# A change to a kernel

A Trainium2 kernel in raw Bass. Each change is traced through the code before it is run; then its result is given, and at the end why.

## The inputs

From the reference program:

~~~python
kernel_name = 'mk_recurrent_d1_jaxref_r8_cbadb0'
_drawn_inputs = setup_inputs
def setup_inputs(seed: int=0):
    np.random.seed(seed)
    _w = jnp.asarray
    def _L0_attn_setup():
        import jax, jax.numpy as jnp
        import numpy as np
        import math
        D_MODEL = 128
        D_QUERY = 64
        key = jax.random.key(seed)
        k1, k2, k3, k4 = jax.random.split(key, 4)
        X = jax.random.normal(k1, (4, 512, D_MODEL), dtype=jnp.float32)
        Wq = jax.random.normal(k2, (D_MODEL, D_QUERY), dtype=jnp.float32) * (1.0 / math.sqrt(D_MODEL))
        Wk = jax.random.normal(k3, (D_MODEL, D_QUERY), dtype=jnp.float32) * (1.0 / math.sqrt(D_MODEL))
        Wv = jax.random.normal(k4, (D_MODEL, D_MODEL), dtype=jnp.float32) * (1.0 / math.sqrt(D_MODEL))
        return {'X': X, 'Wq': Wq, 'Wk': Wk, 'Wv': Wv}
    _L0_attn_in = _L0_attn_setup()
    def _L0_ffn_setup():
        import jax, jax.numpy as jnp
        import numpy as np
        D = 128
        H = 512
        E = 8
        B, N = (2, 256)
        key = jax.random.key(seed)
        ks = jax.random.split(key, 5)
        x = jax.random.normal(ks[0], (B, N, D), dtype=jnp.float32)
        W1 = jax.random.normal(ks[1], (E, D, H), dtype=jnp.float32) / np.sqrt(D)
        W2 = jax.random.normal(ks[2], (E, H, D), dtype=jnp.float32) / np.sqrt(H)
        Wg = jax.random.normal(ks[3], (D, E), dtype=jnp.float32) / np.sqrt(D)
        bg = jax.random.normal(ks[4], (E,), dtype=jnp.float32) * 0.01
        return {'x': x, 'W1': W1, 'W2': W2, 'Wg': Wg, 'bg': bg}
    _L0_ffn_in = _L0_ffn_setup()
    _d = {'L0_attn_X': _L0_attn_in['X'], 'L0_attn_Wq': _L0_attn_in['Wq'], 'L0_attn_Wk': _L0_attn_in['Wk'], 'L0_attn_Wv': _L0_attn_in['Wv'], 'L0_ffn_W1': _L0_ffn_in['W1'], 'L0_ffn_W2': _L0_ffn_in['W2'], 'L0_ffn_Wg': _L0_ffn_in['Wg'], 'L0_ffn_bg': _L0_ffn_in['bg']}
    _x0 = _d['L0_attn_X']
    _d['L0_attn_X'] = jax.random.normal(jax.random.fold_in(jax.random.key(seed), 1), (32, 256, 128), dtype=_x0.dtype)
    del _x0
    return _d
def setup_inputs(seed=0):
    import zlib
    import numpy as np
    out = dict(_drawn_inputs(seed))
    spreads = {}
    factors = {'L0_ffn_bg': 6.415}
    for name, (base, spread) in spreads.items():
        noise = np.random.default_rng([zlib.crc32(name.encode()), seed]).standard_normal(out[name].shape)
        drawn = base * np.exp(spread * noise) if base else spread * noise
        out[name] = jnp.asarray(drawn.astype(out[name].dtype))
    for name, factor in factors.items():
        out[name] = (out[name] * factor).astype(out[name].dtype)
    return out
~~~

## The kernel

This version passes the check below.

~~~python
from contextlib import ExitStack
import concourse.bass as bass
from concourse import mybir
P = 128
ALU = mybir.AluOpType
ACT = mybir.ActivationFunctionType
F32 = mybir.dt.float32
F16 = mybir.dt.float16
I32 = mybir.dt.int32
AX = mybir.AxisListType
EPS = 1e-5
BIG = 3.0e38
XN_SCALE = 1024.0
W_TOP = 16384.0
def pipeline(eng, count, unroll, warm, stages):
    last = count + max(lag for lag, _ in stages)
    lo = -(-warm // unroll) * unroll
    turns = max(0, (count - lo) // unroll)
    hi = lo + turns * unroll
    def peeled(s):
        for lag, step in stages:
            k = s - lag
            if 0 <= k < count:
                step(k, k // unroll, k % unroll, k)
    for s in range(min(lo, last) if turns else last):
        peeled(s)
    if turns:
        with eng.Fori(0, turns) as t:
            for j in range(unroll):
                for lag, step in stages:
                    k = lo + j - lag
                    step(t * unroll + k, t + k // unroll, k % unroll, k)
        for s in range(hi, last):
            peeled(s)
def routed_block(nc, X, Wq, Wk, Wv, W1, W2, Wg, bg, out):
    B, T, D = X.shape
    DQ = Wq.shape[1]
    E, _, H = W1.shape
    TOKENS = B * T
    NT = TOKENS // P
    TB = T // P
    GROUP = 4
    NG = NT // GROUP
    HC = H // P
    SLOTS = NT + E - 1
    NPAD = SLOTS - NT
    ROW = 3 * D + 1
    VW = D + E
    assert D == P and TB == 2 and H == 4 * P
    x_tiles = X.rearrange("b (h p) d -> p (b h) d", p=P)
    out_rows = out.rearrange("b t d -> (b t) d")
    w1_dram = W1.rearrange("e d h -> d e h")
    w2_dram = W2.rearrange("e (c p) d -> p (e c) d", p=P)
    bg_row = bg.rearrange("(o e) -> o e", o=1)
    buf = nc.dram_tensor("sorted_rows", (SLOTS * P, ROW), F32, kind="Internal").ap()
    ctx = ExitStack()
    with ctx:
        def sb(name, shape, dt=F32):
            return ctx.enter_context(nc.sbuf_tensor(name, shape, dt))
        def sem(name):
            return ctx.enter_context(nc.semaphore(name))
        x_all = sb("x_all", [P, NT * D])
        xn_all = sb("xn_all", [P, NT * D])
        xnT_all = sb("xnT_all", [P, NT * P])
        v_all = sb("v_all", [P, NT * VW])
        w1_all = sb("w1_all", [P, E * H])
        w1_hi = sb("w1_hi", [P, E * H], F16)
        w1_lo = sb("w1_lo", [P, E * H], F16)
        w2_all = sb("w2_all", [P, E * H])
        wvg = sb("wvg", [P, VW])
        wq_sb = sb("wq_sb", [P, DQ])
        wk_sb = sb("wk_sb", [P, DQ])
        wqT = sb("wqT", [DQ, P])
        wkT = sb("wkT", [DQ, P])
        a_sb = sb("a_sb", [P, P])
        bg_sb = sb("bg_sb", [P, E])
        ident = sb("ident", [P, P])
        mask = sb("mask", [P, 2 * P])
        stats = sb("stats", [P, 2, GROUP, 6])
        moments = sb("moments", [P, 4, GROUP, 2])
        var_eps = sb("var_eps", [P, 4, GROUP])
        rstd = sb("rstd", [P, 4, GROUP])
        neg_half = sb("neg_half", [P, GROUP])
        xn_ring = sb("xn_ring", [P, 2, GROUP * D])
        xnT_ring = sb("xnT_ring", [P, 2, GROUP * P])
        logits = xn_ring[:, 0, 0:NT * E]
        RC = 4
        C_WORDS = RC * (ROW + D) + 2 * H
        taken = [0]
        def in_x_all(*shape):
            size = 1
            for n in shape:
                size *= n
            view = x_all[:, taken[0]:taken[0] + size]
            taken[0] += size
            if len(shape) == 2:
                return view.rearrange("p (a b) -> p a b", a=shape[0])
            return view
        first_key = sb("first_key", [P, E])
        best = sb("best", [P, NT])
        is_best = in_x_all(NT, E)
        chosen = in_x_all(E, NT)
        running = in_x_all(E, NT)
        zeros = in_x_all(E * NT)
        row_tot = sb("row_tot", [P, E])
        before = sb("before", [P, E])
        below = sb("below", [P, P])
        ones = sb("ones", [P, P])
        total = sb("total", [P, E])
        total_i = sb("total_i", [P, E], I32)
        tiles_i = sb("tiles_i", [P, E], I32)
        tiles = sb("tiles", [P, E])
        tiles_end = sb("tiles_end", [P, E])
        base = sb("base", [P, E])
        cum_total = sb("cum_total", [P, E])
        pads_before = sb("pads_before", [P, E])
        offset = sb("offset", [P, E])
        pos_f = sb("pos_f", [P, NT])
        ids = sb("ids", [P, NT, 2], I32)
        tile_no = sb("tile_no", [P, SLOTS])
        tile_ge = in_x_all(SLOTS, E)
        expert_f = sb("expert_f", [P, SLOTS])
        expert_i = sb("expert_i", [P, SLOTS], I32)
        pad_no = sb("pad_no", [P, NPAD])
        pad_ge = sb("pad_ge", [P, NPAD, E])
        pad_f = sb("pad_f", [P, NPAD])
        pad_i = sb("pad_i", [P, NPAD], I32)
        pad_row = sb("pad_row", [P, ROW])
        w_absmax = sb("w_absmax", [P, 1])
        w_top = sb("w_top", [P, 1])
        w_pow = sb("w_pow", [P, 1])
        w_recip = sb("w_recip", [P, 1])
        w_scale = sb("w_scale", [P, 1])
        h_scale = sb("h_scale", [P, 1])
        taken[0] = C_WORDS
        RB = 4
        y_sb = in_x_all(2, T)
        masked = in_x_all(2, 3 * P)
        neg_max = sb("neg_max", [P, 2, TB])
        probs = sb("probs", [P, 2, 3 * P])
        prob_sum = sb("prob_sum", [P, 4, TB])
        inv_sum = sb("inv_sum", [P, 2, TB])
        probsT = sb("probsT", [P, 2, 3 * P])
        rows = in_x_all(RB * TB, ROW + 1)
        taken[0] = 0
        tile_in = in_x_all(RC, ROW)
        xs_hi = sb("xs_hi", [P, 2, P], F16)
        xs_lo = sb("xs_lo", [P, 2, P], F16)
        hidden = in_x_all(2, H)
        tanh_y = sb("tanh_y", [P, 2, D])
        y_gate = sb("y_gate", [P, 2, D])
        y_att = sb("y_att", [P, 2, D])
        tile_out = in_x_all(RC, D)
        bank = [ctx.enter_context(nc.psum_tensor(f"bank{i}", [P, 512], F32)) for i in range(8)]
        w_loaded = sem("w_loaded")
        w1_loaded = sem("w1_loaded")
        w2_loaded = sem("w2_loaded")
        x_loaded = [sem(f"x_loaded{i}") for i in range(4)]
        const_step = sem("const_step")
        consts_ready = sem("consts_ready")
        wT_done = sem("wT_done")
        wT_copied = sem("wT_copied")
        a_done = sem("a_done")
        a_ready = sem("a_ready")
        stats_done = sem("stats_done")
        moments_ready = sem("moments_ready")
        eps_added = sem("eps_added")
        rstd_ready = sem("rstd_ready")
        xn_ready = sem("xn_ready")
        xn_stored = sem("xn_stored")
        xnT_done = sem("xnT_done")
        xnT_ready = sem("xnT_ready")
        xnT_stored = sem("xnT_stored")
        v_done = sem("v_done")
        v_ready = sem("v_ready")
        route_step = sem("route_step")
        counts_in = sem("counts_in")
        counts_done = sem("counts_done")
        places_ready = sem("places_ready")
        experts_ready = sem("experts_ready")
        pads_ready = sem("pads_ready")
        scale_ready = sem("scale_ready")
        w_split = sem("w_split")
        hi_ready = sem("hi_ready")
        y_done = sem("y_done")
        y_ready = sem("y_ready")
        scores_done = sem("scores_done")
        masked_ready = sem("masked_ready")
        probs_ready = sem("probs_ready")
        probsT_done = sem("probsT_done")
        probsT_ready = sem("probsT_ready")
        att_done = sem("att_done")
        inv_ready = sem("inv_ready")
        row_x = [sem(f"row_x{i}") for i in range(RB)]
        row_xn = sem("row_xn")
        row_ids = sem("row_ids")
        row_att = sem("row_att")
        row_sent = [sem(f"row_sent{i}") for i in range(RB)]
        pads_sent = sem("pads_sent")
        in_loaded = [sem(f"in_loaded{i}") for i in range(RC)]
        xsT_done = sem("xsT_done")
        xs_hi_ready = sem("xs_hi_ready")
        xs_lo_ready = sem("xs_lo_ready")
        up_done = sem("up_done")
        hidden_ready = sem("hidden_ready")
        down_done = sem("down_done")
        tanh_ready = sem("tanh_ready")
        gate_ready = sem("gate_ready")
        gated_ready = sem("gated_ready")
        out_ready = sem("out_ready")
        out_sent = [sem(f"out_sent{i}") for i in range(RC)]
        def steady(eng, *waits):
            counts = [n if isinstance(n, int) else eng.to_reg(n) for _, n in waits]
            eng.wait_ge(consts_ready, 3)
            for (s, _), n in zip(waits, counts):
                eng.wait_ge(s, n)
        block = ctx.enter_context(nc.Block())
        @block.sync
        def _(sp):
            def load_x(g, turn, slot, least):
                if least >= 4:
                    sp.wait_ge(x_loaded[slot], 16 * turn)
                sp.dma_start(x_all[:, bass.ds(g * (GROUP * D), GROUP * D)],
                             x_tiles[:, bass.ds(g * GROUP, GROUP), :]).then_inc(x_loaded[slot], 16)
            def load_row_x(i, turn, slot, least):
                if least >= RB:
                    sp.wait_ge(row_sent[slot], 16 * TB * turn)
                sp.dma_start(rows[:, slot * TB:(slot + 1) * TB, 0:D],
                             x_tiles[:, bass.ds(i * TB, TB), :]).then_inc(row_x[slot], 16)
            def load_tile(k, turn, slot, least):
                if least >= RC:
                    sp.wait_ge(out_sent[slot], 16 * turn)
                sp.dma_start(tile_in[:, slot, :], buf[bass.ds(k * P, P), :]).then_inc(in_loaded[slot], 16)
            for g in range(2):
                load_x(g, 0, g, 0)
            sp.dma_start(wvg[:, 0:D], Wv).then_inc(w_loaded, 16)
            sp.dma_start(wvg[:, D:VW], Wg).then_inc(w_loaded, 16)
            sp.dma_start(wq_sb[:, :], Wq).then_inc(w_loaded, 16)
            sp.dma_start(wk_sb[:, :], Wk).then_inc(w_loaded, 16)
            sp.dma_start(bg_sb[:, :], bg_row.partition_broadcast(P)).then_inc(w_loaded, 16)
            for g in range(2, 4):
                load_x(g, 0, g, 0)
            with sp.Fori(1, NG // 4) as t:
                for j in range(4):
                    load_x(t * 4 + j, t, j, 4)
            sp.dma_start(w1_all[:, :].rearrange("p (e h) -> p e h", e=E), w1_dram).then_inc(w1_loaded, 16)
            sp.dma_start(w2_all[:, :].rearrange("p (c d) -> p c d", d=D), w2_dram).then_inc(w2_loaded, 16)
            sp.wait_ge(xn_ready, NG)
            pipeline(sp, B, RB, RB, [(0, load_row_x)])
            sp.wait_ge(pads_sent, 16 * NPAD)
            for slot in range(RB):
                sp.wait_ge(row_sent[slot], 16 * TB * (B // RB))
            pipeline(sp, SLOTS, RC, RC, [(0, load_tile)])
            for slot in range(RC):
                sp.wait_ge(out_sent[slot], 16 * len(range(slot, SLOTS, RC)))
        @block.gpsimd
        def _(pool):
            pool.memset(neg_half[:, :], -0.5)
            pool.memset(ones[:, :], 1.0)
            pool.memset(ident[:, :], 0.0).then_inc(const_step, 1)
            pool.memset(mask[:, :], 0.0).then_inc(const_step, 1)
            pool.memset(below[:, :], 1.0).then_inc(const_step, 1)
            pool.wait_ge(const_step, 3)
            pool.affine_select(out=ident[:, :], in_=ident[:, :], compare_op=ALU.not_equal, fill=1.0,
                               base=0, pattern=[[-1, P]], channel_multiplier=1).then_inc(consts_ready, 1)
            pool.affine_select(out=mask[:, P:2 * P], in_=mask[:, P:2 * P], compare_op=ALU.is_ge, fill=-BIG,
                               base=0, pattern=[[-1, P]], channel_multiplier=1).then_inc(consts_ready, 1)
            pool.affine_select(out=below[:, :], in_=below[:, :], compare_op=ALU.is_gt, fill=0.0,
                               base=0, pattern=[[1, P]], channel_multiplier=-1).then_inc(consts_ready, 1)
            def rstd_of(g, turn, slot, least):
                steady(pool, (moments_ready, g + 1))
                pool.tensor_scalar(var_eps[:, slot, :], moments[:, slot, :, 1], EPS, None,
                                   ALU.add).then_inc(eps_added, 1)
                pool.wait_ge(eps_added, g + 1)
                pool.tensor_tensor(rstd[:, slot, :], var_eps[:, slot, :], neg_half[:, :],
                                   ALU.pow).then_inc(rstd_ready, 1)
            def store(g, turn, slot, least):
                pool.wait_ge(xn_ready, g + 1)
                pool.tensor_copy(xn_all[:, bass.ds(g * (GROUP * D), GROUP * D)],
                                 xn_ring[:, slot % 2, :]).then_inc(xn_stored, 1)
                pool.wait_ge(xnT_ready, g + 1)
                pool.tensor_copy(xnT_all[:, bass.ds(g * (GROUP * P), GROUP * P)],
                                 xnT_ring[:, slot % 2, :]).then_inc(xnT_stored, 1)
            pool.wait_ge(consts_ready, 3)
            pipeline(pool, NG, 4, 4, [(0, rstd_of), (2, store)])
            pool.iota(ids[:, :, 0], pattern=[[P, NT]], base=0, channel_multiplier=1).then_inc(consts_ready, 1)
            pool.memset(zeros[:, :], 0.0)
            pool.memset(pad_row[:, 0:3 * D], 0.0)
            pool.memset(pad_row[:, 3 * D:ROW].bitcast(I32), TOKENS)
            for e in range(E):
                pool.memset(first_key[:, e:e + 1], float(E - e))
            pool.iota(pad_no[:, :], pattern=[[P, NPAD]], base=0, channel_multiplier=1,
                      allow_small_or_imprecise_dtypes=True)
            pool.iota(tile_no[:, :], pattern=[[1, SLOTS]], base=0, channel_multiplier=0,
                      allow_small_or_imprecise_dtypes=True).then_inc(consts_ready, 1)
            pool.wait_ge(pads_ready, 1)
            for m in range(NPAD):
                pool.indirect_dma_start(out=buf[:, :], in_=pad_row[:, :], in_offset=None,
                                        out_offset=bass.IndirectOffsetOnAxis(ap=pad_i[:, m:m + 1], axis=0),
                                        bounds_check=SLOTS * P - 1,
                                        oob_is_err=False).then_inc(pads_sent, 16)
            def send(i, turn, slot, least):
                steady(pool, (row_x[slot], 16 * (turn + 1)), (row_xn, i + 1), (row_ids, i + 1),
                       (row_att, i + 1))
                for h in range(TB):
                    r = rows[:, slot * TB + h, :]
                    pool.indirect_dma_start(
                        out=buf[:, :], in_=r[:, 0:ROW], in_offset=None,
                        out_offset=bass.IndirectOffsetOnAxis(ap=r[:, ROW:ROW + 1].bitcast(I32), axis=0),
                        bounds_check=SLOTS * P - 1, oob_is_err=False).then_inc(row_sent[slot], 16)
            pipeline(pool, B, RB, RB, [(0, send)])
            def send_out(k, turn, slot, least):
                steady(pool, (out_ready, k + 1))
                pool.indirect_dma_start(
                    out=out_rows, in_=tile_out[:, slot, :], in_offset=None,
                    out_offset=bass.IndirectOffsetOnAxis(
                        ap=tile_in[:, slot, 3 * D:ROW].bitcast(I32), axis=0),
                    bounds_check=TOKENS - 1, oob_is_err=False).then_inc(out_sent[slot], 16)
            pipeline(pool, SLOTS, RC, RC, [(0, send_out)])
        @block.scalar
        def _(act):
            act.wait_ge(wT_done, 2)
            act.copy(wqT[:, :], bank[7][0:DQ, 0:P]).then_inc(wT_copied, 1)
            act.copy(wkT[:, :], bank[7][0:DQ, P:2 * P]).then_inc(wT_copied, 1)
            act.wait_ge(a_done, 1)
            act.copy(a_sb[:, :], bank[7][:, 2 * P:3 * P]).then_inc(a_ready, 1)
            def xnT_out(g, turn, slot, least):
                act.wait_ge(xnT_done, g + 1)
                if least >= 2:
                    act.wait_ge(v_done, g - 1)
                    act.wait_ge(xnT_stored, g - 1)
                act.copy(xnT_ring[:, slot % 2, :], bank[slot % 2][:, :]).then_inc(xnT_ready, 1)
            def v_out(g, turn, slot, least):
                act.wait_ge(v_done, g + 1)
                for h in range(2):
                    last = act.copy(v_all[:, bass.ds(g * (GROUP * VW) + h * 2 * VW, 2 * VW)],
                                    bank[2 + 2 * (slot % 2) + h][:, 0:2 * VW])
                last.then_inc(v_ready, 1)
            pipeline(act, NG, 4, 4, [(0, xnT_out), (1, v_out)])
            act.wait_ge(scale_ready, 1)
            def y_out(i, turn, slot, least):
                act.wait_ge(y_done, i + 1)
                if least >= 2:
                    act.wait_ge(scores_done, i - 1)
                act.copy(y_sb[:, slot % 2, :],
                         bank[6 + slot % 2][:, 0:T]).then_inc(y_ready, 1)
            def softmax(i, turn, slot, least):
                s = slot % 2
                act.wait_ge(masked_ready, i + 1)
                if least >= 2:
                    act.wait_ge(probsT_done, i - 1)
                if least >= 4:
                    act.wait_ge(inv_ready, i - 3)
                act.activation(probs[:, s, 0:P], masked[:, s, 0:P], ACT.Exp, bias=neg_max[:, s, 0:1],
                               scale=-1.0, accum_out=prob_sum[:, slot, 0:1])
                act.activation(probs[:, s, P:3 * P], masked[:, s, P:3 * P], ACT.Exp, bias=neg_max[:, s, 1:2],
                               scale=-1.0, accum_out=prob_sum[:, slot, 1:2]).then_inc(probs_ready, 1)
            def rest(i, turn, slot, least):
                if least >= RB:
                    act.wait_ge(row_sent[slot], 16 * TB * turn)
                act.copy(rows[:, slot * TB:(slot + 1) * TB, D:2 * D],
                         xn_all[:, bass.ds(i * (TB * D), TB * D)].rearrange("p (n d) -> p n d", d=D)
                         ).then_inc(row_xn, 1)
                act.activation(w1_hi[:, bass.ds(i * P, P)], w1_all[:, bass.ds(i * P, P)], ACT.Copy,
                               scale=w_scale[:, 0:1]).then_inc(hi_ready, 1)
            pipeline(act, B, 4, 8, [(0, y_out), (1, softmax), (2, rest)])
            def gelu(k, turn, slot, least):
                s = slot % 2
                act.wait_ge(up_done, k + 1)
                if least >= 2:
                    act.wait_ge(down_done, k - 1)
                act.activation(hidden[:, s, :], bank[s][:, :], ACT.Gelu_apprx_tanh,
                               scale=h_scale[:, 0:1]).then_inc(hidden_ready, 1)
            def tanh(k, turn, slot, least):
                s = slot % 2
                act.wait_ge(down_done, k + 1)
                if least >= 2:
                    act.wait_ge(gate_ready, k - 1)
                act.activation(tanh_y[:, s, :], bank[2 + s][:, 0:D], ACT.Tanh,
                               scale=0.5).then_inc(tanh_ready, 1)
            pipeline(act, SLOTS, 4, 4, [(0, gelu), (1, tanh)])
        @block.vector
        def _(dve):
            def stats_of(g, turn, slot, least):
                dve.wait_ge(x_loaded[slot], 16 * (turn + 1))
                if least >= 2:
                    dve.wait_ge(moments_ready, g - 1)
                for j in range(GROUP):
                    last = dve.bn_stats(stats[:, slot % 2, j, :],
                                        x_all[:, bass.ds(g * (GROUP * D) + j * D, D)])
                last.then_inc(stats_done, 1)
                if least >= 4:
                    dve.wait_ge(xn_ready, g - 3)
                    dve.wait_ge(eps_added, g - 3)
                steady(dve, (stats_done, g + 1))
                for j in range(GROUP):
                    last = dve.bn_aggr(moments[:, slot, j, :], stats[:, slot % 2, j, :])
                last.then_inc(moments_ready, 1)
            def normalise(g, turn, slot, least):
                dve.wait_ge(rstd_ready, g + 1)
                dve.wait_ge(moments_ready, g + 1)
                if least >= 2:
                    dve.wait_ge(xnT_done, g - 1)
                    dve.wait_ge(xn_stored, g - 1)
                for j in range(GROUP):
                    last = dve.tensor_scalar(xn_ring[:, slot % 2, j * D:(j + 1) * D],
                                             x_all[:, bass.ds(g * (GROUP * D) + j * D, D)],
                                             moments[:, slot, j, 0:1], rstd[:, slot, j:j + 1],
                                             ALU.subtract, ALU.mult)
                last.then_inc(xn_ready, 1)
            dve.wait_ge(consts_ready, 3)
            pipeline(dve, NG, 4, 4, [(0, stats_of), (1, normalise)])
            steps = [0]
            def then(ins):
                steps[0] += 1
                ins.then_inc(route_step, 1)
                dve.wait_ge(route_step, steps[0])
            lg = logits.rearrange("p (n e) -> p n e", e=E)
            chosen_flat = chosen[:, :, :].rearrange("p e n -> p (e n)")
            running_flat = running[:, :, :].rearrange("p e n -> p (e n)")
            by_tile = chosen[:, :, :].rearrange("p e n -> p n e")
            run_by_tile = running[:, :, :].rearrange("p e n -> p n e")
            dve.wait_ge(v_ready, NG)
            dve.wait_ge(xn_stored, NG)
            dve.wait_ge(consts_ready, 5)
            dve.wait_ge(w_loaded, 80)
            then(dve.tensor_tensor(lg, v_all[:, :].rearrange("p (n v) -> p n v", v=VW)[:, :, D:VW],
                                   bg_sb[:, None, :].broadcast_to([P, NT, E]), ALU.add))
            then(dve.tensor_reduce(best[:, :], lg, AX.X, ALU.max))
            then(dve.tensor_tensor(is_best[:, :, :], lg, best[:, :, None].broadcast_to([P, NT, E]), ALU.is_ge))
            then(dve.tensor_tensor(is_best[:, :, :], is_best[:, :, :],
                                   first_key[:, None, :].broadcast_to([P, NT, E]), ALU.mult))
            then(dve.tensor_reduce(best[:, :], is_best[:, :, :], AX.X, ALU.max))
            then(dve.tensor_tensor(by_tile, first_key[:, None, :].broadcast_to([P, NT, E]),
                                   best[:, :, None].broadcast_to([P, NT, E]), ALU.is_equal))
            then(dve.tensor_tensor_scan(running_flat, zeros[:, :], chosen_flat, 0.0, ALU.add, ALU.add))
            dve.memset(before[:, 0:1], 0.0)
            then(dve.tensor_copy(before[:, 1:E], running[:, 0:E - 1, NT - 1]))
            then(dve.tensor_tensor(row_tot[:, :], running[:, :, NT - 1], before[:, :], ALU.subtract))
            dve.engine_nop().then_inc(counts_in, 1)
            dve.wait_ge(counts_done, 1)
            lower = bank[5][:, 0:E]
            then(dve.tensor_copy(total[:, :], bank[5][:, E:2 * E]))
            then(dve.tensor_scalar(total_i[:, :], total[:, :], float(P - 1), None, ALU.add))
            then(dve.tensor_scalar(tiles_i[:, :], total_i[:, :], 7, None, ALU.arith_shift_right))
            then(dve.tensor_copy(tiles[:, :], tiles_i[:, :]))
            then(dve.tensor_tensor_scan(tiles_end[:, :], zeros[:, 0:E], tiles[:, :], 0.0, ALU.add, ALU.add))
            then(dve.tensor_tensor(base[:, :], tiles_end[:, :], tiles[:, :], ALU.subtract))
            then(dve.tensor_scalar(base[:, :], base[:, :], float(P), None, ALU.mult))
            then(dve.tensor_tensor(offset[:, :], base[:, :], before[:, :], ALU.subtract))
            then(dve.scalar_tensor_tensor(offset[:, :], offset[:, :], -1.0, lower, ALU.add, ALU.add))
            then(dve.tensor_tensor(run_by_tile, run_by_tile, offset[:, None, :].broadcast_to([P, NT, E]), ALU.add))
            then(dve.tensor_tensor(running_flat, running_flat, chosen_flat, ALU.mult))
            then(dve.tensor_reduce(pos_f[:, :], run_by_tile, AX.X, ALU.add))
            dve.tensor_copy(ids[:, :, 1], pos_f[:, :]).then_inc(places_ready, 1)
            then(dve.tensor_tensor_scan(cum_total[:, :], zeros[:, 0:E], total[:, :], 0.0, ALU.add, ALU.add))
            then(dve.tensor_tensor(cum_total[:, :], cum_total[:, :], total[:, :], ALU.subtract))
            then(dve.tensor_tensor(pads_before[:, :], base[:, :], cum_total[:, :], ALU.subtract))
            then(dve.tensor_tensor(pad_ge[:, :, :], pad_no[:, :, None].broadcast_to([P, NPAD, E]),
                                   pads_before[:, None, :].broadcast_to([P, NPAD, E]), ALU.is_ge))
            then(dve.tensor_tensor(pad_ge[:, :, :], pad_ge[:, :, :],
                                   total[:, None, :].broadcast_to([P, NPAD, E]), ALU.mult))
            then(dve.tensor_reduce(pad_f[:, :], pad_ge[:, :, :], AX.X, ALU.add))
            dve.tensor_tensor(pad_i[:, :], pad_f[:, :], pad_no[:, :], ALU.add).then_inc(pads_ready, 1)
            then(dve.tensor_tensor(tile_ge[:, :, :], tile_no[:, :, None].broadcast_to([P, SLOTS, E]),
                                   tiles_end[:, None, :].broadcast_to([P, SLOTS, E]), ALU.is_ge))
            then(dve.tensor_reduce(expert_f[:, :], tile_ge[:, :, :], AX.X, ALU.add))
            dve.tensor_scalar(expert_i[:, :], expert_f[:, :], float(E - 1), None,
                              ALU.min).then_inc(experts_ready, 1)
            dve.wait_ge(w1_loaded, 16)
            then(dve.tensor_reduce(w_absmax[:, :], w1_all[:, :], AX.X, ALU.max, apply_absolute_value=True))
            dve.engine_nop().then_inc(counts_in, 1)
            dve.wait_ge(counts_done, 2)
            then(dve.tensor_reduce(w_top[:, :], bank[5][:, 0:P], AX.X, ALU.max))
            then(dve.tensor_scalar(w_top[:, :], w_top[:, :], 1e-30, None, ALU.max))
            then(dve.tensor_scalar(w_pow[:, :].bitcast(I32), w_top[:, :].bitcast(I32), 0x7F800000, None,
                                   ALU.bitwise_and))
            then(dve.reciprocal(w_recip[:, :], w_pow[:, :]))
            then(dve.tensor_scalar(h_scale[:, :], w_pow[:, :], 1.0 / (W_TOP * XN_SCALE), None, ALU.mult))
            dve.tensor_scalar(w_scale[:, :], w_recip[:, :], W_TOP, None, ALU.mult).then_inc(scale_ready, 1)
            dve.wait_ge(scale_ready, 1)
            dve.wait_ge(places_ready, 1)
            def mask_max(i, turn, slot, least):
                s = slot % 2
                if least >= 2:
                    dve.wait_ge(probs_ready, i - 1)
                steady(dve, (scores_done, i + 1))
                dve.tensor_tensor_reduce(masked[:, s, 0:P], bank[s][:, 0:P], mask[:, P:2 * P],
                                         -(DQ ** -0.5), BIG, ALU.add, ALU.min, neg_max[:, s, 0:1])
                dve.tensor_tensor_reduce(masked[:, s, P:3 * P], bank[s][:, P:3 * P], mask[:, :],
                                         -(DQ ** -0.5), BIG, ALU.add, ALU.min,
                                         neg_max[:, s, 1:2]).then_inc(masked_ready, 1)
            def probsT_out(i, turn, slot, least):
                s = slot % 2
                dve.wait_ge(probsT_done, i + 1)
                if least >= 2:
                    dve.wait_ge(att_done, i - 1)
                dve.tensor_copy(probsT[:, s, :], bank[2 + s][:, 0:3 * P]).then_inc(probsT_ready, 1)
            def att_out(i, turn, slot, least):
                s = slot % 2
                dve.wait_ge(probs_ready, i + 1)
                if least >= 2:
                    dve.wait_ge(row_att, i - 1)
                dve.reciprocal(inv_sum[:, s, :], prob_sum[:, slot, :]).then_inc(inv_ready, 1)
                dve.wait_ge(hi_ready, i + 1)
                dve.scalar_tensor_tensor(w1_lo[:, bass.ds(i * P, P)], w1_all[:, bass.ds(i * P, P)],
                                         w_scale[:, 0:1], w1_hi[:, bass.ds(i * P, P)], ALU.mult,
                                         ALU.subtract).then_inc(w_split, 1)
                if least >= RB:
                    dve.wait_ge(row_sent[slot], 16 * TB * turn)
                r = rows[:, slot * TB:(slot + 1) * TB, :]
                dve.tensor_copy(r[:, :, 3 * D:3 * D + 2].bitcast(I32),
                                ids[:, bass.ds(i * TB, TB), :]).then_inc(row_ids, 1)
                dve.wait_ge(att_done, i + 1)
                dve.wait_ge(inv_ready, i + 1)
                dve.tensor_tensor(r[:, :, 2 * D:3 * D],
                                  bank[4 + s][:, 0:T].rearrange("p (n d) -> p n d", d=D),
                                  inv_sum[:, s, :, None].broadcast_to([P, TB, D]),
                                  ALU.mult).then_inc(row_att, 1)
            pipeline(dve, B, 4, 8, [(0, mask_max), (1, probsT_out), (2, att_out)])
            def split_xs(k, turn, slot, least):
                s = slot % 2
                dve.wait_ge(xsT_done, k + 1)
                if least >= 2:
                    dve.wait_ge(up_done, k - 1)
                xsT = bank[4 + s][:, 0:P]
                dve.tensor_scalar(xs_hi[:, s, :], xsT, XN_SCALE, None, ALU.mult).then_inc(xs_hi_ready, 1)
                dve.wait_ge(xs_hi_ready, k + 1)
                dve.scalar_tensor_tensor(xs_lo[:, s, :], xsT, XN_SCALE, xs_hi[:, s, :], ALU.mult,
                                         ALU.subtract).then_inc(xs_lo_ready, 1)
            def combine(k, turn, slot, least):
                s = slot % 2
                dve.wait_ge(tanh_ready, k + 1)
                if least >= 2:
                    dve.wait_ge(gated_ready, k - 1)
                dve.scalar_tensor_tensor(y_gate[:, s, :], tanh_y[:, s, :], 1.0,
                                         bank[2 + s][:, 0:D], ALU.add,
                                         ALU.mult).then_inc(gate_ready, 1)
                dve.wait_ge(gate_ready, k + 1)
                if least >= 2:
                    dve.wait_ge(out_ready, k - 1)
                dve.tensor_tensor(y_att[:, s, :], y_gate[:, s, :], tile_in[:, slot, 2 * D:3 * D],
                                  ALU.mult).then_inc(gated_ready, 1)
                dve.wait_ge(gated_ready, k + 1)
                if least >= RC:
                    dve.wait_ge(out_sent[slot], 16 * turn)
                dve.scalar_tensor_tensor(tile_out[:, slot, :], y_att[:, s, :], 0.5, tile_in[:, slot, 0:D],
                                         ALU.mult, ALU.add).then_inc(out_ready, 1)
            pipeline(dve, SLOTS, 4, 8, [(0, split_xs), (3, combine)])
        @block.tensor
        def _(pe):
            pe.wait_ge(consts_ready, 3)
            pe.wait_ge(w_loaded, 80)
            pe.transpose(bank[7][0:DQ, 0:P], wq_sb[:, :], ident[:, :]).then_inc(wT_done, 1)
            pe.transpose(bank[7][0:DQ, P:2 * P], wk_sb[:, :], ident[:, :]).then_inc(wT_done, 1)
            pe.wait_ge(wT_copied, 2)
            pe.matmul(bank[7][:, 2 * P:3 * P], wqT[:, :], wkT[:, :], start=True, stop=True).then_inc(a_done, 1)
            def xnT_of(g, turn, slot, least):
                pe.wait_ge(xn_ready, g + 1)
                if least >= 2:
                    pe.wait_ge(xnT_ready, g - 1)
                for j in range(GROUP):
                    last = pe.transpose(bank[slot % 2][:, j * P:(j + 1) * P],
                                        xn_ring[:, slot % 2, j * D:(j + 1) * D], ident[:, :])
                last.then_inc(xnT_done, 1)
            def v_of(g, turn, slot, least):
                pe.wait_ge(xnT_ready, g + 1)
                if least >= 2:
                    pe.wait_ge(v_ready, g - 1)
                for j in range(GROUP):
                    b = bank[2 + 2 * (slot % 2) + j // 2]
                    last = pe.matmul(b[:, (j % 2) * VW:(j % 2 + 1) * VW],
                                     xnT_ring[:, slot % 2, j * P:(j + 1) * P], wvg[:, :],
                                     start=True, stop=True)
                last.then_inc(v_done, 1)
            pipeline(pe, NG, 4, 4, [(0, xnT_of), (1, v_of)])
            pe.wait_ge(a_ready, 1)
            pe.wait_ge(counts_in, 1)
            pe.matmul(bank[5][:, 0:E], below[:, :], row_tot[:, :], start=True, stop=True)
            pe.matmul(bank[5][:, E:2 * E], ones[:, :], row_tot[:, :], start=True,
                      stop=True).then_inc(counts_done, 1)
            pe.wait_ge(counts_in, 2)
            pe.matmul(bank[5][:, 0:P], w_absmax[:, 0:1].broadcast_to([P, P]), ident[:, :], start=True,
                      stop=True).then_inc(counts_done, 1)
            pe.wait_ge(v_ready, NG)
            pe.wait_ge(xnT_stored, NG)
            def y_of(i, turn, slot, least):
                if least >= 2:
                    pe.wait_ge(y_ready, i - 1)
                pe.matmul(bank[6 + slot % 2][:, 0:T], a_sb[:, :],
                          xnT_all[:, bass.ds(i * T, T)], start=True, stop=True).then_inc(y_done, 1)
            def scores_of(i, turn, slot, least):
                s = slot % 2
                pe.wait_ge(y_ready, i + 1)
                if least >= 2:
                    pe.wait_ge(masked_ready, i - 1)
                pe.matmul(bank[s][:, 0:P], y_sb[:, s, 0:P], xnT_all[:, bass.ds(i * T, P)],
                          start=True, stop=True)
                pe.matmul(bank[s][:, P:3 * P], y_sb[:, s, P:2 * P], xnT_all[:, bass.ds(i * T, T)],
                          start=True, stop=True).then_inc(scores_done, 1)
            def probsT_of(i, turn, slot, least):
                s = slot % 2
                pe.wait_ge(probs_ready, i + 1)
                if least >= 2:
                    pe.wait_ge(probsT_ready, i - 1)
                for j in range(3):
                    last = pe.transpose(bank[2 + s][:, j * P:(j + 1) * P], probs[:, s, j * P:(j + 1) * P],
                                        ident[:, :])
                last.then_inc(probsT_done, 1)
            def att_of(i, turn, slot, least):
                s = slot % 2
                pe.wait_ge(probsT_ready, i + 1)
                if least >= 2:
                    pe.wait_ge(row_att, i - 1)
                o = bank[4 + s][:, 0:T]
                v0, v1 = (v_all[:, bass.ds(i * (TB * VW) + h * VW, D)] for h in range(TB))
                pe.matmul(o[:, 0:D], probsT[:, s, 0:P], v0, start=True, stop=True)
                pe.matmul(o[:, D:2 * D], probsT[:, s, P:2 * P], v0, start=True, stop=False)
                pe.matmul(o[:, D:2 * D], probsT[:, s, 2 * P:3 * P], v1, start=False,
                          stop=True).then_inc(att_done, 1)
            pipeline(pe, B, 4, 8, [(0, y_of), (1, scores_of), (2, probsT_of), (3, att_of)])
            pe.wait_ge(experts_ready, 1)
            pe.wait_ge(w_split, B)
            pe.wait_ge(w2_loaded, 16)
            def xsT_of(k, turn, slot, least):
                s = slot % 2
                pe.wait_ge(in_loaded[slot], 16 * (turn + 1))
                if least >= 2:
                    pe.wait_ge(xs_lo_ready, k - 1)
                pe.transpose(bank[4 + s][:, 0:P], tile_in[:, slot, D:2 * D],
                             ident[:, :]).then_inc(xsT_done, 1)
            def up(k, turn, slot, least):
                e = pe.value_load(expert_i[0:1, bass.ds(k, 1)], min_val=0, max_val=E - 1)
                s = slot % 2
                pe.wait_ge(xs_lo_ready, k + 1)
                if least >= 2:
                    pe.wait_ge(hidden_ready, k - 1)
                for c in range(HC):
                    h = bank[s][:, c * P:(c + 1) * P]
                    hi = w1_hi[:, bass.ds(e * H + c * P, P)]
                    lo = w1_lo[:, bass.ds(e * H + c * P, P)]
                    pe.matmul(h, hi, xs_hi[:, s, :], start=True, stop=False)
                    pe.matmul(h, hi, xs_lo[:, s, :], start=False, stop=False)
                    last = pe.matmul(h, lo, xs_hi[:, s, :], start=False, stop=True)
                last.then_inc(up_done, 1)
            def down(k, turn, slot, least):
                e = pe.value_load(expert_i[0:1, bass.ds(k, 1)], min_val=0, max_val=E - 1)
                s = slot % 2
                pe.wait_ge(hidden_ready, k + 1)
                if least >= 2:
                    pe.wait_ge(gate_ready, k - 1)
                for c in range(HC):
                    last = pe.matmul(bank[2 + s][:, 0:D], hidden[:, s, c * P:(c + 1) * P],
                                     w2_all[:, bass.ds(e * H + c * P, P)], start=(c == 0),
                                     stop=(c == HC - 1))
                last.then_inc(down_done, 1)
            pipeline(pe, SLOTS, 4, 4, [(0, xsT_of), (1, up), (2, down)])
_INS = ['L0_attn_X', 'L0_attn_Wq', 'L0_attn_Wk', 'L0_attn_Wv', 'L0_ffn_W1', 'L0_ffn_W2', 'L0_ffn_Wg', 'L0_ffn_bg']
_OUT = ((32, 256, 128), 'float32')
def kernel(**inputs):
    import numpy as _np
    import concourse.bacc as _bacc
    from concourse import mybir as _mybir
    from concourse.bass_utils import run_bass_kernel_spmd as _run
    nc = _bacc.Bacc("TRN2", target_bir_lowering=False, num_devices=1)
    arrays, args = {}, []
    for name in _INS:
        a = _np.ascontiguousarray(inputs[name])
        arrays[f"in_{name}_dram"] = a
        args.append(nc.dram_tensor(f"in_{name}_dram", a.shape, _mybir.dt.from_np(a.dtype), kind="ExternalInput").ap())
    shape, dtype = _OUT
    args.append(nc.dram_tensor("out_dram", shape, _mybir.dt.from_np(_np.dtype(dtype)), kind="ExternalOutput").ap())
    routed_block(nc, *args)
    r = _run(nc, [arrays], core_ids=[0])
    return r.results[0]["out_dram"]
~~~

## The check

Each version is built for the chip and then run in the instruction-level simulator with its race detector on. The run must end, and the outputs must be finite and agree with the reference within bounds. A version can fail by a data race, a semaphore race, a deadlock, NaN or inf, wrong values, a read of memory that it has not written, or a refusal by the build. The simulator fills memory that was never written with NaN and refuses most reads of bytes that still belong to an earlier tile.

## Change 1, to the kernel above

~~~diff
--- before.py
+++ after.py
@@ -84,8 +84,6 @@
         xn_ring = sb("xn_ring", [P, 2, GROUP * D])
         xnT_ring = sb("xnT_ring", [P, 2, GROUP * P])
         logits = xn_ring[:, 0, 0:NT * E]
-        RC = 4
-        C_WORDS = RC * (ROW + D) + 2 * H
         taken = [0]
         def in_x_all(*shape):
             size = 1
@@ -101,7 +99,7 @@
         is_best = in_x_all(NT, E)
         chosen = in_x_all(E, NT)
         running = in_x_all(E, NT)
-        zeros = in_x_all(E * NT)
+        zeros = sb("zeros", [P, E * NT])
         row_tot = sb("row_tot", [P, E])
         before = sb("before", [P, E])
         below = sb("below", [P, P])
@@ -126,15 +124,14 @@
         pad_f = sb("pad_f", [P, NPAD])
         pad_i = sb("pad_i", [P, NPAD], I32)
         pad_row = sb("pad_row", [P, ROW])
-        w_absmax = sb("w_absmax", [P, 1])
+        w_sum = sb("w_sum", [P, 1])
         w_top = sb("w_top", [P, 1])
         w_pow = sb("w_pow", [P, 1])
         w_recip = sb("w_recip", [P, 1])
         w_scale = sb("w_scale", [P, 1])
         h_scale = sb("h_scale", [P, 1])
-        taken[0] = C_WORDS
         RB = 4
-        y_sb = in_x_all(2, T)
+        y_sb = sb("y_sb", [P, 2, T])
         masked = in_x_all(2, 3 * P)
         neg_max = sb("neg_max", [P, 2, TB])
         probs = sb("probs", [P, 2, 3 * P])
@@ -143,13 +140,14 @@
         probsT = sb("probsT", [P, 2, 3 * P])
         rows = in_x_all(RB * TB, ROW + 1)
         taken[0] = 0
+        RC = 8
         tile_in = in_x_all(RC, ROW)
         xs_hi = sb("xs_hi", [P, 2, P], F16)
         xs_lo = sb("xs_lo", [P, 2, P], F16)
         hidden = in_x_all(2, H)
-        tanh_y = sb("tanh_y", [P, 2, D])
-        y_gate = sb("y_gate", [P, 2, D])
-        y_att = sb("y_att", [P, 2, D])
+        tanh_y = in_x_all(2, D)
+        y_gate = in_x_all(2, D)
+        y_att = in_x_all(2, D)
         tile_out = in_x_all(RC, D)
         bank = [ctx.enter_context(nc.psum_tensor(f"bank{i}", [P, 512], F32)) for i in range(8)]
         w_loaded = sem("w_loaded")
@@ -167,7 +165,7 @@
         eps_added = sem("eps_added")
         rstd_ready = sem("rstd_ready")
         xn_ready = sem("xn_ready")
-        xn_stored = sem("xn_stored")
+        xn_stored = [sem(f"xn_stored{i}") for i in range(2)]
         xnT_done = sem("xnT_done")
         xnT_ready = sem("xnT_ready")
         xnT_stored = sem("xnT_stored")
@@ -179,6 +177,7 @@
         places_ready = sem("places_ready")
         experts_ready = sem("experts_ready")
         pads_ready = sem("pads_ready")
+        w_summed = sem("w_summed")
         scale_ready = sem("scale_ready")
         w_split = sem("w_split")
         hi_ready = sem("hi_ready")
@@ -231,6 +230,13 @@
                 if least >= RC:
                     sp.wait_ge(out_sent[slot], 16 * turn)
                 sp.dma_start(tile_in[:, slot, :], buf[bass.ds(k * P, P), :]).then_inc(in_loaded[slot], 16)
+            def load_rest(g, turn, slot, least):
+                if least >= 2:
+                    load_x(g, turn, slot, least)
+            def store_xn(g, turn, slot, least):
+                sp.wait_ge(xn_ready, g + 1)
+                sp.dma_start(xn_all[:, bass.ds(g * (GROUP * D), GROUP * D)],
+                             xn_ring[:, slot % 2, :]).then_inc(xn_stored[slot % 2], 16)
             for g in range(2):
                 load_x(g, 0, g, 0)
             sp.dma_start(wvg[:, 0:D], Wv).then_inc(w_loaded, 16)
@@ -238,13 +244,7 @@
             sp.dma_start(wq_sb[:, :], Wq).then_inc(w_loaded, 16)
             sp.dma_start(wk_sb[:, :], Wk).then_inc(w_loaded, 16)
             sp.dma_start(bg_sb[:, :], bg_row.partition_broadcast(P)).then_inc(w_loaded, 16)
-            for g in range(2, 4):
-                load_x(g, 0, g, 0)
-            with sp.Fori(1, NG // 4) as t:
-                for j in range(4):
-                    load_x(t * 4 + j, t, j, 4)
-            sp.dma_start(w1_all[:, :].rearrange("p (e h) -> p e h", e=E), w1_dram).then_inc(w1_loaded, 16)
-            sp.dma_start(w2_all[:, :].rearrange("p (c d) -> p c d", d=D), w2_dram).then_inc(w2_loaded, 16)
+            pipeline(sp, NG, 4, 4, [(0, load_rest), (4, store_xn)])
             sp.wait_ge(xn_ready, NG)
             pipeline(sp, B, RB, RB, [(0, load_row_x)])
             sp.wait_ge(pads_sent, 16 * NPAD)
@@ -267,24 +267,7 @@
                                base=0, pattern=[[-1, P]], channel_multiplier=1).then_inc(consts_ready, 1)
             pool.affine_select(out=below[:, :], in_=below[:, :], compare_op=ALU.is_gt, fill=0.0,
                                base=0, pattern=[[1, P]], channel_multiplier=-1).then_inc(consts_ready, 1)
-            def rstd_of(g, turn, slot, least):
-                steady(pool, (moments_ready, g + 1))
-                pool.tensor_scalar(var_eps[:, slot, :], moments[:, slot, :, 1], EPS, None,
-                                   ALU.add).then_inc(eps_added, 1)
-                pool.wait_ge(eps_added, g + 1)
-                pool.tensor_tensor(rstd[:, slot, :], var_eps[:, slot, :], neg_half[:, :],
-                                   ALU.pow).then_inc(rstd_ready, 1)
-            def store(g, turn, slot, least):
-                pool.wait_ge(xn_ready, g + 1)
-                pool.tensor_copy(xn_all[:, bass.ds(g * (GROUP * D), GROUP * D)],
-                                 xn_ring[:, slot % 2, :]).then_inc(xn_stored, 1)
-                pool.wait_ge(xnT_ready, g + 1)
-                pool.tensor_copy(xnT_all[:, bass.ds(g * (GROUP * P), GROUP * P)],
-                                 xnT_ring[:, slot % 2, :]).then_inc(xnT_stored, 1)
-            pool.wait_ge(consts_ready, 3)
-            pipeline(pool, NG, 4, 4, [(0, rstd_of), (2, store)])
             pool.iota(ids[:, :, 0], pattern=[[P, NT]], base=0, channel_multiplier=1).then_inc(consts_ready, 1)
-            pool.memset(zeros[:, :], 0.0)
             pool.memset(pad_row[:, 0:3 * D], 0.0)
             pool.memset(pad_row[:, 3 * D:ROW].bitcast(I32), TOKENS)
             for e in range(E):
@@ -293,6 +276,15 @@
                       allow_small_or_imprecise_dtypes=True)
             pool.iota(tile_no[:, :], pattern=[[1, SLOTS]], base=0, channel_multiplier=0,
                       allow_small_or_imprecise_dtypes=True).then_inc(consts_ready, 1)
+            def rstd_of(g, turn, slot, least):
+                steady(pool, (moments_ready, g + 1))
+                pool.tensor_scalar(var_eps[:, slot, :], moments[:, slot, :, 1], EPS, None,
+                                   ALU.add).then_inc(eps_added, 1)
+                pool.wait_ge(eps_added, g + 1)
+                pool.tensor_tensor(rstd[:, slot, :], var_eps[:, slot, :], neg_half[:, :],
+                                   ALU.pow).then_inc(rstd_ready, 1)
+            pool.wait_ge(consts_ready, 3)
+            pipeline(pool, NG, 4, 4, [(0, rstd_of)])
             pool.wait_ge(pads_ready, 1)
             for m in range(NPAD):
                 pool.indirect_dma_start(out=buf[:, :], in_=pad_row[:, :], in_offset=None,
@@ -324,12 +316,15 @@
             act.copy(wkT[:, :], bank[7][0:DQ, P:2 * P]).then_inc(wT_copied, 1)
             act.wait_ge(a_done, 1)
             act.copy(a_sb[:, :], bank[7][:, 2 * P:3 * P]).then_inc(a_ready, 1)
+            act.dma_start(w1_all[:, :].rearrange("p (e h) -> p e h", e=E), w1_dram).then_inc(w1_loaded, 16)
+            act.dma_start(w2_all[:, :].rearrange("p (c d) -> p c d", d=D), w2_dram).then_inc(w2_loaded, 16)
             def xnT_out(g, turn, slot, least):
                 act.wait_ge(xnT_done, g + 1)
                 if least >= 2:
                     act.wait_ge(v_done, g - 1)
-                    act.wait_ge(xnT_stored, g - 1)
                 act.copy(xnT_ring[:, slot % 2, :], bank[slot % 2][:, :]).then_inc(xnT_ready, 1)
+                act.copy(xnT_all[:, bass.ds(g * (GROUP * P), GROUP * P)],
+                         bank[slot % 2][:, :]).then_inc(xnT_stored, 1)
             def v_out(g, turn, slot, least):
                 act.wait_ge(v_done, g + 1)
                 for h in range(2):
@@ -337,6 +332,8 @@
                                     bank[2 + 2 * (slot % 2) + h][:, 0:2 * VW])
                 last.then_inc(v_ready, 1)
             pipeline(act, NG, 4, 4, [(0, xnT_out), (1, v_out)])
+            act.wait_ge(w1_loaded, 16)
+            act.activation(w1_lo[:, :], w1_all[:, :], ACT.Abs, accum_out=w_sum[:, 0:1]).then_inc(w_summed, 1)
             act.wait_ge(scale_ready, 1)
             def y_out(i, turn, slot, least):
                 act.wait_ge(y_done, i + 1)
@@ -401,7 +398,7 @@
                 dve.wait_ge(moments_ready, g + 1)
                 if least >= 2:
                     dve.wait_ge(xnT_done, g - 1)
-                    dve.wait_ge(xn_stored, g - 1)
+                    dve.wait_ge(xn_stored[slot % 2], 8 * (g - slot % 2))
                 for j in range(GROUP):
                     last = dve.tensor_scalar(xn_ring[:, slot % 2, j * D:(j + 1) * D],
                                              x_all[:, bass.ds(g * (GROUP * D) + j * D, D)],
@@ -421,7 +418,8 @@
             by_tile = chosen[:, :, :].rearrange("p e n -> p n e")
             run_by_tile = running[:, :, :].rearrange("p e n -> p n e")
             dve.wait_ge(v_ready, NG)
-            dve.wait_ge(xn_stored, NG)
+            dve.wait_ge(xn_stored[0], 16 * NG // 2)
+            dve.wait_ge(xn_stored[1], 16 * NG // 2)
             dve.wait_ge(consts_ready, 5)
             dve.wait_ge(w_loaded, 80)
             then(dve.tensor_tensor(lg, v_all[:, :].rearrange("p (n v) -> p n v", v=VW)[:, :, D:VW],
@@ -467,11 +465,8 @@
             then(dve.tensor_reduce(expert_f[:, :], tile_ge[:, :, :], AX.X, ALU.add))
             dve.tensor_scalar(expert_i[:, :], expert_f[:, :], float(E - 1), None,
                               ALU.min).then_inc(experts_ready, 1)
-            dve.wait_ge(w1_loaded, 16)
-            then(dve.tensor_reduce(w_absmax[:, :], w1_all[:, :], AX.X, ALU.max, apply_absolute_value=True))
-            dve.engine_nop().then_inc(counts_in, 1)
             dve.wait_ge(counts_done, 2)
-            then(dve.tensor_reduce(w_top[:, :], bank[5][:, 0:P], AX.X, ALU.max))
+            then(dve.tensor_reduce(w_top[:, :], bank[4][:, 0:P], AX.X, ALU.max))
             then(dve.tensor_scalar(w_top[:, :], w_top[:, :], 1e-30, None, ALU.max))
             then(dve.tensor_scalar(w_pow[:, :].bitcast(I32), w_top[:, :].bitcast(I32), 0x7F800000, None,
                                    ALU.bitwise_and))
@@ -546,7 +541,7 @@
                     dve.wait_ge(out_sent[slot], 16 * turn)
                 dve.scalar_tensor_tensor(tile_out[:, slot, :], y_att[:, s, :], 0.5, tile_in[:, slot, 0:D],
                                          ALU.mult, ALU.add).then_inc(out_ready, 1)
-            pipeline(dve, SLOTS, 4, 8, [(0, split_xs), (3, combine)])
+            pipeline(dve, SLOTS, RC, RC + 3, [(0, split_xs), (3, combine)])
         @block.tensor
         def _(pe):
             pe.wait_ge(consts_ready, 3)
@@ -558,7 +553,7 @@
             def xnT_of(g, turn, slot, least):
                 pe.wait_ge(xn_ready, g + 1)
                 if least >= 2:
-                    pe.wait_ge(xnT_ready, g - 1)
+                    pe.wait_ge(xnT_stored, g - 1)
                 for j in range(GROUP):
                     last = pe.transpose(bank[slot % 2][:, j * P:(j + 1) * P],
                                         xn_ring[:, slot % 2, j * D:(j + 1) * D], ident[:, :])
@@ -579,8 +574,8 @@
             pe.matmul(bank[5][:, 0:E], below[:, :], row_tot[:, :], start=True, stop=True)
             pe.matmul(bank[5][:, E:2 * E], ones[:, :], row_tot[:, :], start=True,
                       stop=True).then_inc(counts_done, 1)
-            pe.wait_ge(counts_in, 2)
-            pe.matmul(bank[5][:, 0:P], w_absmax[:, 0:1].broadcast_to([P, P]), ident[:, :], start=True,
+            pe.wait_ge(w_summed, 1)
+            pe.matmul(bank[4][:, 0:P], w_sum[:, 0:1].broadcast_to([P, P]), ident[:, :], start=True,
                       stop=True).then_inc(counts_done, 1)
             pe.wait_ge(v_ready, NG)
             pe.wait_ge(xnT_stored, NG)
@@ -654,7 +649,7 @@
                                      w2_all[:, bass.ds(e * H + c * P, P)], start=(c == 0),
                                      stop=(c == HC - 1))
                 last.then_inc(down_done, 1)
-            pipeline(pe, SLOTS, 4, 4, [(0, xsT_of), (1, up), (2, down)])
+            pipeline(pe, SLOTS, RC, 4, [(0, xsT_of), (1, up), (2, down)])
 _INS = ['L0_attn_X', 'L0_attn_Wq', 'L0_attn_Wk', 'L0_attn_Wv', 'L0_ffn_W1', 'L0_ffn_W2', 'L0_ffn_Wg', 'L0_ffn_bg']
 _OUT = ((32, 256, 128), 'float32')
 def kernel(**inputs):
~~~

### Trace

Constants: B=32, T=256, NT=64, NG=16, E=8, H=512, SLOTS=71, NPAD=7, ROW=385, VW=136. `x_all` holds 8192 words per partition.

1. The diff, hunk by hunk.
- `RC`, `C_WORDS` removed from the top.
- `zeros` leaves `x_all` and becomes its own tensor `sb("zeros", [P, E * NT])`.
- `w_absmax` renamed `w_sum`; `taken[0] = C_WORDS` removed; `y_sb` gets its own tensor; `masked` and `rows` move inside `x_all`.
- `RC = 8`; `tanh_y`, `y_gate`, `y_att` move into `x_all`.
- `xn_stored` becomes two semaphores; `w_summed` is new.
- Sync: `load_rest`, `store_xn` (DMA `xn_ring` to `xn_all`); W1/W2 loads leave sync.
- Pool: `store` removed; the constants move ahead of `rstd_of`; `pool.memset(zeros[:, :], 0.0)` is deleted.
- Scalar: W1/W2 DMAs; second copy into `xnT_all`; Abs activation into `w1_lo` with `accum_out=w_sum`.
- Vector: new `xn_stored` counts; abs-max reduce removed; `w_top` read from `bank[4]`; last pipeline unrolled by RC.
- Tensor: `xnT_of` waits on `xnT_stored`; scale matmul into `bank[4]` after `w_summed`; last pipeline unrolled by RC.

2. Who writes `zeros`? In the old code the only writer was `pool.memset(zeros[:, :], 0.0)`. That line carries a minus in the pool hunk, and the added pool lines are `rstd_of`, `wait_ge(consts_ready, 3)` and the pipeline call. The kept memsets write `neg_half`, `ones`, `ident`, `mask`, `below`, `pad_row` and `first_key`. On vector the only memset is `dve.memset(before[:, 0:1], 0.0)`. The readers remain: `dve.tensor_tensor_scan(running_flat, zeros[:, :], chosen_flat, 0.0, ALU.add, ALU.add)`, then `zeros[:, 0:E]` in the scans for `tiles_end` and `cum_total`. Since `zeros` is now a separate tensor, the X loads do not cover its bytes either. The first scan reads 512 words per partition that nothing has written, on every schedule. What remains is whether something earlier stops the build or run.

3. Layout in `x_all`. `is_best` 0-512, `chosen` 512-1024, `running` 1024-1536, `tile_ge` 1536-2104 (71×8=568), `masked` 2104-2872, `rows` 8×386=3088 words, 2872-5960. Last phase from 0: `tile_in` 8×385=3080, `hidden` 3080-4104, three 256-word buffers to 4872, `tile_out` 4872-5896. Everything is below 8192. Growth outside: `zeros` 2048 bytes plus `y_sb` 2048, minus 3072 for the three moved buffers, is 1024 bytes.

4. Is that growth near the limit? Bytes per partition: `x_all`, `xn_all`, `xnT_all` 98304; `v_all` 34816; W1/W2 tensors 16384+8192+8192+16384=49152; rings 8192; `probs`, `probsT` 6144; `zeros`, `y_sb` 4096; `wvg` 544, `wq`/`wk` 512, `wqT`/`wkT` 1024, `a_sb`, `ident`, `below`, `ones` 2048, `mask` 1024; `pad_row` 1540; `xs_*` 1024; `ids` 512; `best`, `pos_f` 512; three SLOTS vectors 852; the rest about 1300. Sum about 211,600. The Trainium skill, SBUF — State Buffer, puts usable space at about 208 KiB, 212,992 bytes. It fits by more than 1 KB before allocator padding, which is not printed; a refusal is possible but not shown.

5. Sync pipeline, `pipeline(sp, 16, 4, 4, ...)`: last=20, lo=4, turns=3, hi=16. Peeled s=0..3: `load_rest` loads g=2,3. Loop t=0, j=0: `load_x(4)` waits `x_loaded[0] >= 16`, then `store_xn(0)` waits `xn_ready >= 1`. `normalise(0)` follows `stats_of(1)`, which needs only groups 0 and 1, already loaded. `normalise(2)` waits `xn_stored[0] >= 8*2 = 16`, met by store 0. `normalise(3)`: `xn_stored[1] >= 16`, store 1. `normalise(4)`: 32, store 2, issued at s=6, needing `xn_ready >= 3`. Last, `normalise(15)`: 8×14=112, seven stores 1..13. No cycle forms.

6. Can two stores be in flight on one `xn_stored` semaphore? Store g+2 waits `xn_ready >= g+3`, and `normalise(g+2)` waited for store g in full. So each count means a definite DMA. The final waits `16 * NG // 2` = 128 equal eight stores each. They also order the `logits` write into `xn_ring` after store 14; the transposes of that slot are covered by `v_ready >= NG`. Closed.

7. Removed `store` block: its waits on `xn_ready` and `xnT_ready` go with it. `xnT_ring` now has only `v_of` as reader, guarded by `act.wait_ge(v_done, g - 1)`. `bank[slot % 2]` has two scalar readers; `pe.wait_ge(xnT_stored, g - 1)` is raised by the second copy, and both sit on the scalar queue, which the Trainium skill, PSUM — Partial Sum Buffer, calls strict FIFO. Should the detector not credit the first copy, the first copy of group g−2 is still covered for g≥3 by `v_of(g-2)` waiting on `xnT_ready`; at g=2, `v_of(0)` runs at step 1, before `xnT_of(2)`. The wait is therefore already met in PE program order.

8. `consts_ready` now reaches 5 early. Waits for 3 could, in principle, see increments 4 and 5 from the iotas. All five come from the pool queue in order, so the count 3 names the third `affine_select`; whether the detector accepts completion order on pool, the Trainium skill does not say. A slight risk of a semaphore complaint, before step 2's read.

9. The Abs activation runs after scalar's first pipeline and `w1_loaded`: FP32 SBUF in, F16 out, 4096 elements, FP32 accumulator. The later vector writes of `w1_lo` follow `counts_done >= 2`, which follows `w_summed`. `bank[4]` last read by `v_out(15)` on scalar, before the Abs, and PE's earlier matmul waited `counts_in`, behind `v_ready >= 16`. The vector reads of `bank[5]` no longer share a bank with this matmul. `att_of(0)` rewrites `bank[4]` after `probsT_ready`, later on vector than the `w_top` reduce. A row sum of about 4096×0.07≈290 gives `w_pow` 256, `w_scale` 64: smaller F16 values, finite.

10. Later aliasing, briefly. `load_row_x` writes `rows` at 2872 and above after `xn_ready >= NG`; the routing views end at 2104, so no overlap. `tile_in` loads follow `pads_sent` and all `row_sent`. The scalar last pipeline uses only `slot % 2`, so its unroll of 4 agrees with RC=8 elsewhere. PE: lo=8, turns=7; vector: lo=16, turns=6; `slot = k % 8` throughout. These come after step 2 in any case.

11. Weighing. The first phase runs to its end by steps 5-7; steps 4 and 8 are only possible faults. Step 2 is certain: the first `tensor_tensor_scan` reads `zeros`, never written. The check lists a read of unwritten memory as a failure of its own. If the read were let through, NaN fill would spread into `running` and the indices, and show up as NaN instead. The forecast is failure at that scan, by a read of unwritten memory.

Verdict before the run: it reads memory that it has not written, or goes out of bounds (chance of passing: 2 in 100).

### Result

The version read memory that it had not written, or went out of bounds.

~~~text
RuntimeError: Attempt to read data for sbuf tensor zeros (id: 32) accessed memory that's uninitialized
~~~

## Trying a fix

Step 2 of the trace found this fault: the message's sbuf tensor `zeros` is the new separate allocation, its `pool.memset(zeros[:, :], 0.0)` was deleted, and `dve.tensor_tensor_scan(running_flat, zeros[:, :], ...)` reads it. The memset must return before the `tile_no` iota, whose increment makes vector's wait for 5 hold.

~~~diff
--- before.py
+++ after.py
@@ -269,4 +269,5 @@
                                base=0, pattern=[[1, P]], channel_multiplier=-1).then_inc(consts_ready, 1)
             pool.iota(ids[:, :, 0], pattern=[[P, NT]], base=0, channel_multiplier=1).then_inc(consts_ready, 1)
+            pool.memset(zeros[:, :], 0.0)
             pool.memset(pad_row[:, 0:3 * D], 0.0)
             pool.memset(pad_row[:, 3 * D:ROW].bitcast(I32), TOKENS)
~~~

The memset fills all 512 words of `zeros` and stands ahead of the `tile_no` iota on the pool queue, so `dve.wait_ge(consts_ready, 5)` covers it as it covers `first_key`. The separate tensor shares no bytes with the X loads, and no space or count changes. The remaining risk is a hidden fault: increments 4 and 5 of `consts_ready` against waits for 3, or the Abs sum, the `bank[4]` reuse or the ring of 8 tiles. Each of these looks ordered. Chance of passing: 84 in 100.

The patched version passed the check.

The run confirms the memset and its place ahead of the `tile_no` iota. The patch cures the fault and gives up nothing of the change. "The memset must return before the `tile_no` iota" is too strong: a vector memset ahead of the first scan, with a wait between the two, would also do. The Abs sum, the `bank[4]` reuse and the ring of 8 tiles ran only together, and the patched version was not run on a chip.

## Why change 1 failed

The deciding rule comes from the check: bytes must be written before they are read. In the original kernel the memset stood on the pool queue ahead of the `tile_no` iota that raises `consts_ready` to 5, and vector passed `dve.wait_ge(consts_ready, 5)` before its scans.

A chip could be harmed too (not run). The code adds `zeros` into the running counts, so nonzero leftover bytes can shift `pos_f` and `ids` and send rows to the wrong places in `buf`.

The trace in hindsight. The forecast was right, by the right cause. Step 2 decided it: it listed the memset targets and found no writer of `zeros`.

Step 4's count holds. The rest comes to 1,276 bytes and the sum to 211,572, so the unpadded margin to about 212,800 is about 1,200 bytes. The step left allocator padding open, since it is not printed.

The last sentence of step 10, "These come after step 2 in any case", is false for `load_row_x`: its first four loads follow only `sp.wait_ge(xn_ready, NG)` and the earlier sync code, so they can run before the scan. The forecast did not depend on this.

The failing version built and reached the read, which settles the space doubt. The patched version keeps the early `consts_ready` increments, so step 8's doubt drew no complaint in the simulator. An increment that a `wait_ge` did not count is safe when it is ordered after the increments that the `wait_ge` counted.

To carry over. When a change moves or reorders a block of constant set-up, list every constant tensor that is still read and find its writing line in the new code, ahead of the increment its reader waits on.
